# A change to a kernel

A Trainium2 kernel in Tile. Each change is traced through the code before it is run; then its result is given, and at the end why.

## The inputs

From the reference program:

~~~python
kernel_name = 'mk_gps_d1_gnn_r16_032e58'
~~~

The reference program's inputs, by name, type and shape:

~~~text
x: float32 [3125, 256]
src: int32 [103125]
dst: int32 [103125]
edge_type_8: int32 [103125]
L0_gnn_weights: float32 [3, 8, 256, 256]
L0_gnn_roots: float32 [3, 256, 256]
L0_gnn_biases: float32 [3, 256]
L0_mix_W_qkv: float32 [256, 384]
L0_mix_W_out: float32 [128, 256]
L0_mix_b_out: float32 [256]
L0_ffn_Wr: float32 [256, 8]
L0_ffn_br: float32 [8]
L0_ffn_ln_g: float32 [8, 256]
L0_ffn_ln_b: float32 [8, 256]
L0_ffn_W1: float32 [8, 256, 1024]
L0_ffn_b1: float32 [8, 1024]
L0_ffn_W2: float32 [8, 1024, 256]
L0_ffn_b2: float32 [8, 256]
~~~

## The kernel

This version passes the check below. Parts that the changes do not touch are left out, as marked.

~~~python
import math
from contextlib import ExitStack
import concourse.bass as bass
import concourse.tile as tile
from concourse import mybir
from concourse.bass import ds
from concourse._compat import with_exitstack
F32 = mybir.dt.float32
F16 = mybir.dt.float16
F8 = mybir.dt.float8e4
BF16 = mybir.dt.bfloat16
I32 = mybir.dt.int32
U32 = mybir.dt.uint32
AF = mybir.ActivationFunctionType
OP = mybir.AluOpType
AX = mybir.AxisListType
PSUM = bass.MemoryType.PSUM
DRAM = bass.MemoryType.DRAM
N, D, E, R, L = 3125, 256, 103125, 8, 3
P = 128
NB = (N + P - 1) // P
LAST = N - (NB - 1) * P
NPAD = NB * P
NT = (E + P - 1) // P
PAD_DST = NPAD - 1
NE, H = 8, 1024
HEADS, DH = 4, 32
EPS = 1e-5
# ... lines 29 to 44 stand in the diff
    return k * (max(n, 128) / 2.4 + 3)
def windows():
    nrand = E - N
    edge = []
    for j in range(NB + 1):
        n = min(j * P, N)
        p = n / N
        edge.append((n * E / N, 4.5 * math.sqrt(nrand * p * (1 - p))))
    span = []
    for j in range(NB):
        a = edge[j][0] - edge[j][1]
        z = edge[j + 1][0] + edge[j + 1][1]
        ta = max(0, math.floor(a / P))
        tb = min(NT, math.ceil(z / P))
        if j == NB - 1:
            tb = NT
        span.append((ta, tb))
    return span
def phase_plan(i):
    n, k, o = PHASES[i]
    if o is None:
        b0 = sum(p[0] for p in PHASES[:i])
        pairs = 2 * sum(rows_of(b) for b in range(b0, b0 + n))
        o = (pairs + NE * (P - 1)) // P
    return n, k, o
@with_exitstack
# ... lines 71 to 86 stand in the diff
    Yf = dram.tile([NPAD * R, D], F32, name="Yf")
# ... lines 88 to 93 stand in the diff
    wq2 = dram.tile([NE, P, A2], F16, name="wq2")
    plan = [phase_plan(i) for i in range(len(PHASES))]
    nslot = [(NE * k + o) * P for _, k, o in plan]
    xg = [dram.tile([n, 2 * D], F16, name=f"xg{i}") for i, n in enumerate(nslot)]
    yg = [dram.tile([n, D], F32, name=f"yg{i}") for i, n in enumerate(nslot)]
    Ht = dram.tile([NB, P, 4 * P], F16, name="Ht")
    Cd = [dram.tile([P, NC, R * P], F8, name=f"Cd{s}") for s in range(NB)]
    cp = ctx.enter_context(tc.tile_pool(name="cp", bufs=1))
    wp = ctx.enter_context(tc.tile_pool(name="wp", bufs=2))
    banks = {}
    def psum(**bufs):
# ... lines 105 to 107 left out
        banks["pool"] = banks["open"].enter_context(tc.tile_pool(name="psum", bufs=1, space=PSUM))
        banks["bufs"] = dict(bufs, ps=8 - sum(bufs.values()))
    def ptile(shape, dt=F32, kind="ps"):
        kind = kind if kind in banks["bufs"] else "ps"
        return banks["pool"].tile(shape, dt, name=kind, tag=kind, bufs=banks["bufs"][kind])
    psum(tf=7)
    iota = cp.tile([P, P], F32, name="iota")
    iota16 = cp.tile([P, P], F16, name="iota16")
    ident = cp.tile([P, P], F32, name="ident")
    ident16 = cp.tile([P, P], F16, name="ident16")
    before = cp.tile([P, P], BF16, name="before")
    diff_i = cp.tile([P, P], I32, name="diff_i")
    nc.gpsimd.iota(diff_i, pattern=[[1, P]], base=0, channel_multiplier=-1)
    nc.vector.tensor_scalar(ident16, diff_i, 0.0, None, op0=OP.is_equal)
    iota_i = cp.tile([P, P], I32, name="iota_i")
    nc.gpsimd.iota(iota_i, pattern=[[1, P]], base=0, channel_multiplier=0)
    nc.gpsimd.tensor_copy(iota, iota_i)
    nc.gpsimd.tensor_copy(iota16, iota_i)
# ... lines 126 to 131 left out
    ones_row = ones[0:1, :]
    ones_col = ones[:, 0:1]
    def rsqrt(var, n, dst):
        v = wp.tile([P, 8], F32, name="rs_v")[:, :n]
        nc.vector.tensor_scalar(v, var, EPS, None, op0=OP.add)
        i = wp.tile([P, 8], I32, name="rs_i")[:, :n]
        nc.vector.tensor_scalar(i, v.bitcast(I32), 1, None, op0=OP.arith_shift_right)
        nc.vector.tensor_scalar(i, i, -1.0, float(0x5F3759DF), op0=OP.mult, op1=OP.add)
        q = i.bitcast(F32)
        for it in range(3):
            z = wp.tile([P, 8], F32, name="rs_z")[:, :n]
            nc.vector.tensor_mul(z, q, q)
            nc.vector.tensor_mul(z, z, v)
            nc.vector.tensor_scalar(z, z, -0.5, 1.5, op0=OP.mult, op1=OP.add)
            nc.vector.tensor_mul(dst if it == 2 else q, q, z)
    def stats(src, mv):
        st = wp.tile([P, 6], F32, name="bn_st")
        nc.vector.bn_stats(st, src)
        nc.vector.bn_aggr(mv, st)
    def halves(hi, lo, src):
        nc.vector.tensor_copy(hi, src)
        nc.vector.tensor_sub(lo, src, hi)
    bad = cp.tile([P, 1], F32, name="bad")
    mxg = cp.tile([P, L + 1], F32, name="mxg")
    nc.gpsimd.memset(mxg, 0.0)
    mxw = cp.tile([P, L], F32, name="mxw")
    nc.gpsimd.memset(mxg[:, 0:1], D ** 0.5)
    def guard(src, ax=AX.X, col=L):
        m = wp.tile([P, 1], F32, name="gm")
        nc.vector.tensor_reduce(m, src, ax, OP.max, apply_absolute_value=True)
        nc.vector.tensor_tensor(mxg[:, col:col + 1], m, mxg[:, col:col + 1], op=OP.max)
    mid = ExitStack()
    mc = mid.enter_context(tc.tile_pool(name="mc", bufs=1))
# ... lines 165 to 171 stand in the diff
    gwp = early.enter_context(tc.tile_pool(name="gwp", bufs=1))
    yp = early.enter_context(tc.tile_pool(name="yp", bufs=2))
# ... lines 174 to 179 stand in the diff
        for r in range(0, R, 2):
            for k in range(2):
                st = gwp.tile([P, 2 * D], F32, name="gst", bufs=3)
                nc.sync.dma_start(st.rearrange("p (r c) -> p r c", r=2), gw[l, r:r + 2, k * P:(k + 1) * P, :].rearrange("r p c -> p r c"))
                hi = t[:, 0, k, r * D:(r + 2) * D]
                nc.scalar.activation(hi, st, AF.Copy, scale=SW)
                nc.vector.scalar_tensor_tensor(t[:, 1, k, r * D:(r + 2) * D], st, SW, hi, op0=OP.mult, op1=OP.subtract)
# ... lines 187 to 190 left out
        nc.sync.dma_start(st.rearrange("p (k c) -> p k c", k=2), groot[l].rearrange("(k p) c -> p k c", p=P))
        halves(rt[:, 0].rearrange("p k c -> p (k c)"), rt[:, 1].rearrange("p k c -> p (k c)"), st)
        yield 0, 800
    def guard_w(l):
        guard(rootw[l][:, 0], AX.XY)
        guard(W[l][:, 0], AX.XY)
        mw = wp.tile([P, 4], F32, name="mw")
        for c in range(4):
            pt = ptile([P, 512])
            for k in range(2):
                ab = gwp.tile([P, 512], F32, name="gst", bufs=3)
                aw = ab.bitcast(F16)[:, :512]
                nc.scalar.activation(aw, W[l][:, 0, k, c * 512:(c + 1) * 512], AF.Abs, scale=1.0 / SW)
                nc.tensor.matmul(pt, ones16, aw, start=(k == 0), stop=(k == 1))
            nc.vector.tensor_reduce(mw[:, c:c + 1], pt, AX.X, OP.max)
            yield mm_ns(512, 2), 610
        nc.vector.tensor_reduce(mxw[:, l:l + 1], mw, AX.X, OP.max)
        yield 0, 100
    THREE = ((0, 0), (0, 1), (1, 0))
    def transform(ht, b, l, keep=None):
        ys = yp.tile([P, R, 2, D], F16, name="ys")
        for c in range(4):
            pt = ptile([P, 512], kind="tf")
# ... lines 214 to 219 left out
            hi = ys[:, 2 * c:2 * c + 2, 0, :]
            p3 = pt.rearrange("p (r d) -> p r d", r=2)
            nc.scalar.activation(hi, p3, AF.Copy, scale=1.0 / SW)
            nc.vector.scalar_tensor_tensor(ys[:, 2 * c:2 * c + 2, 1, :], p3, 1.0 / SW, hi, op0=OP.mult, op1=OP.subtract)
            yield mm_ns(512, 6), 610
        nc.sync.dma_start(Y[l][b * P * R:(b + 1) * P * R].rearrange("(p r) c -> p (r c)", r=R), ys.rearrange("p r a d -> p (r a d)"))
        if keep is not None:
            keep.append(ys)
# ... lines 228 to 230 left out
    def root_term(ht, b, l, kind="tf"):
        pt = ptile([P, D], kind=kind)
# ... lines 233 to 237 left out
        nc.vector.tensor_add(rootS[:, b, :], pt, bias_bc[:, l, :])
    def turn(hq, ht):
        tp = ptile([P, 4, P], F16, kind="tf")
        hf = hq.rearrange("p a d -> p (a d)")
        for q in range(4):
            nc.tensor.transpose(tp[:, q, :], hf[:, q * P:(q + 1) * P], ident16)
        nc.scalar.activation(ht.rearrange("p a k c -> p (a k) c"), tp.rearrange("p q c -> p q c"), AF.Copy)
    def edges(ed):
        st_ = ed.tile([P, NT], I32, name="st_")
        tt_ = ed.tile([P, NT], I32, name="tt_")
        dt_ = ed.tile([P, NT], I32, name="dt_")
        nc.sync.dma_start(st_, src_t)
        nc.sync.dma_start(tt_, typ_t)
        nc.sync.dma_start(dt_, dst_t)
        nc.gpsimd.tensor_scalar(gidx, st_, R, None, op0=OP.mult)
# ... lines 253 to 260 stand in the diff
        nc.gpsimd.tensor_copy(src_f[:, 0:2, :], sh)
        nc.gpsimd.tensor_scalar(src_f[:, 0:2, :], src_f[:, 0:2, :], 1.0, None, op0=OP.add)
        nc.gpsimd.tensor_copy(src_f[:, 2, :], tt_[:, :TD])
        nc.gpsimd.tensor_scalar(src_f[:, 2, :], src_f[:, 2, :], float(HP), None, op0=OP.mult)
        viol = ed.tile([P, NT], F32, name="viol")
        low = ed.tile([P, NT], F32, name="low")
        t = 0
        while t < NT:
            js = [j for j, (a, z) in enumerate(span) if a <= t < z]
            u = t
            while u < NT and [j for j, (a, z) in enumerate(span) if a <= u < z] == js:
                u += 1
            lo, hi = js[0] * P, (js[-1] + 1) * P
            nc.gpsimd.tensor_scalar(low[:, t:u], df[:, t:u], float(lo), None, op0=OP.is_lt)
            nc.gpsimd.tensor_scalar(viol[:, t:u], df[:, t:u], float(hi), None, op0=OP.is_ge)
# ... lines 276 to 281 stand in the diff
    groups = [(b, min(2, NB - b)) for b in range(0, NB, 2)]
    xs_ = {}
    def load_x(g):
        b0, nb = groups[g]
        t = ed.tile([P, 2, D], F32, name="x0", bufs=4)
        if b0 + nb == NB:
# ... lines 288 to 294 left out
    first = load_w(0)
    for _ in range(2):
        next(first)
    load_x(1)
    for _ in first:
        pass
    load_x(2)
    nc.sync.dma_start(bias_bc, bass.AP(tensor=gbias.tensor, offset=gbias.offset, ap=[[0, P], [D, L], [1, D]]))
    nc.gpsimd.tensor_scalar(ident, diff_i, 0.0, None, op0=OP.is_equal)
    nc.gpsimd.tensor_scalar(before, diff_i, 0.0, None, op0=OP.is_gt)
    edges(ed)
    def first_rows(g):
# ... lines 307 to 309 left out
        xg_ = xs_.pop(g)
        mv = wp.tile([P, 2, 2], F32, name="mv0")
        for i in range(nb):
            stats(xg_[:, i, :], mv[:, i, :])
        rs = wp.tile([P, 2], F32, name="rs0")
        rsqrt(mv[:, :nb, 1], nb, rs[:, :nb])
        hts = []
        for i in range(nb):
            b = b0 + i
            xn = wp.tile([P, D], F32, name="xn")
            nc.vector.tensor_scalar(xn, xg_[:, i, :], mv[:, i, 0:1], rs[:, i:i + 1], op0=OP.subtract, op1=OP.mult)
            nc.sync.dma_start(Hs[b * P:(b + 1) * P], xn)
            hq = wp.tile([P, 2, D], F16, name="hq")
            nc.scalar.activation(hq[:, 0], xn, AF.Copy)
            nc.vector.tensor_sub(hq[:, 1], xn, hq[:, 0])
            ht = ed.tile([P, 2, 2, P], F16, name="ht0", bufs=5)
            turn(hq, ht)
            nc.sync.dma_start(Ht[b], ht.rearrange("p a k c -> p (a k c)"))
            hts.append((b, ht))
# ... lines 329 to 336 left out
    psum(acc=2, tf=3)
    def mix(mp):
# ... lines 339 to 377 left out
        pt = ptile([P, 512])
# ... lines 379 to 385 left out
        for b in range(NB):
# ... lines 387 to 400 left out
            v1 = mp.tile([P, P + 2], F32, name="v1", bufs=2)
# ... lines 402 to 415 left out
        pt = ptile([P, 512])
# ... lines 417 to 420 left out
        pt = ptile([P, 512])
# ... lines 422 to 425 left out
        pt = ptile([P, 512])
# ... lines 427 to 429 left out
        nc.vector.tensor_scalar(pf, pt, SW, None, op0=OP.mult)
# ... lines 431 to 469 left out
    def after(ins, others, how="Sync"):
        for o in others:
            tc.add_manual_dep(ins, o.name, mybir.DependencyInfo(getattr(mybir.DependencyClass, how), mybir.DependencyReason.DATA), reason="rows in DRAM")
    def prep(pp):
        for e in range(NE):
            for k in range(2):
                wt = pp.tile([P, H], F32, name="wt")
                ld = nc.sync.dma_start(wt, w1[e, k * P:(k + 1) * P, :])
                after(ld.ins, walked[-1:], "NoSync")
# ... lines 479 to 481 left out
                nc.vector.scalar_tensor_tensor(hl[:, 1, :], wt, gs[:, k, e:e + 1], hl[:, 0, :], op0=OP.mult, op1=OP.subtract)
                yield 250, 550
                nc.sync.dma_start(wq1[e, :, :2 * H].rearrange("p (a k h) -> p a k h", a=2, k=2)[:, :, k, :], hl.bitcast(I32))
                pb = ptile([P, 8])
# ... lines 486 to 491 left out
            nc.sync.dma_start(wq1[e, :, 2 * H:], b1_t[:, e, :].bitcast(I32))
            for k in range(2):
                wt = pp.tile([P, H], F32, name="wt")
                ld = nc.sync.dma_start(wt.rearrange("p (c d) -> p c d", d=D), w2[e, k * 512:(k + 1) * 512, :].rearrange("(c p) d -> p c d", p=P))
                after(ld.ins, walked[-1:], "NoSync")
                yield 250, 550
                hl = pp.tile([P, 2, H], F16, name="hl")
                nc.scalar.activation(hl[:, 0, :], wt, AF.Copy, scale=WS)
                nc.vector.scalar_tensor_tensor(hl[:, 1, :], wt, WS, hl[:, 0, :], op0=OP.mult, op1=OP.subtract)
# ... lines 501 to 505 left out
    nc.gpsimd.tensor_scalar(iq, iota[:, :NQ], 2.0, None, op0=OP.add)
    ip1 = cp.tile([P, P], F16, name="ip1")
    nc.gpsimd.tensor_scalar(ip1, iota, 1.0, None, op0=OP.add)
    counted = []
    def counts(kp):
        itd = kp.tile([P, R * HP], F16, name="itd")
        nc.gpsimd.tensor_copy(itd[:, :P], iota)
        for i in range(2):
            w = P << i
            nc.gpsimd.tensor_scalar(itd[:, w:2 * w], itd[:, :w], float(w), None, op0=OP.add)
        csum = kp.tile([P, NC, NB, 2], F32, name="csum")
        rkm = kp.tile([P, NC], F32, name="rkm")
        TM = max(tb - ta for ta, tb in span[:NC])
# ... lines 519 to 527 stand in the diff
            nc.vector.tensor_mul(sv, sv, src_f[:, 0, ta:tb])
            hf = row("hf_")
            nc.vector.tensor_scalar(hf, dl, float(HP), None, op0=OP.is_ge)
            td = row("td", F16)
            nc.vector.scalar_tensor_tensor(td, hf, -float(HP), dl, op0=OP.mult, op1=OP.add)
            nc.vector.tensor_add(td, src_f[:, 2, ta:tb], td)
            bv = row("bv")
            nc.vector.scalar_tensor_tensor(bv, sv, 2.0, hf, op0=OP.mult, op1=OP.add)
            qa = kp.tile([P, TM, 2, NQ], F16, name="qa")[:, :n]
            oh = qa[:, :, 0, :2 * NB].bitcast(BF16)
            nc.vector.tensor_tensor(oh, iq[:, None, :2 * NB].to_broadcast([P, n, 2 * NB]), bv[:, :, None].to_broadcast([P, n, 2 * NB]), op=OP.is_equal)
            rk = row("rk_")
# ... lines 540 to 542 left out
            for t0 in range(0, n, 10):
                m = min(10, n - t0)
                for t in range(t0, t0 + m):
# ... lines 546 to 549 left out
                pr = ptile([P, 10, 2 * NB])
                nc.tensor.matmul(pr[:, :m], before, oh[:, t0:t0 + m], start=True, stop=False)
                nc.tensor.matmul(pr[:, :m], onesb, cum[:, t0:t0 + m], start=False, stop=True)
                yield mm_ns(500, 2), 0
                for t in range(t0, t0 + m):
                    scr = kp.tile([P, 2 * NB], F32, name="scr_", bufs=2)
                    nc.vector.scalar_tensor_tensor(scr, pr[:, t - t0], 1.0, oh[:, t], op0=OP.mult, op1=OP.mult, accum_out=rk[:, t:t + 1])
                    if t % 5 == 4:
                        yield 0, 480
            h2 = row("h2")
            nc.vector.tensor_scalar(h2, sv, float(b + 1), None, op0=OP.is_equal)
            nc.vector.scalar_tensor_tensor(h2, rk, float(P), h2, op0=OP.is_ge, op1=OP.mult)
            nc.vector.scalar_tensor_tensor(rk, h2, -float(P), rk, op0=OP.mult, op1=OP.add)
            nc.vector.tensor_reduce(rkm[:, b:b + 1], rk, AX.X, OP.max)
            nc.vector.scalar_tensor_tensor(bv, h2, float(2 * NB - 2 * b), bv, op0=OP.mult, op1=OP.add)
            q3 = qa[:, :, 0, :]
            nc.vector.tensor_tensor(q3, iq[:, None, :].to_broadcast([P, n, NQ]), bv[:, :, None].to_broadcast([P, n, NQ]), op=OP.is_equal)
            yield 0, 2500
            nc.vector.tensor_tensor(qa[:, :, 1, :], q3, td[:, :, None].to_broadcast([P, n, NQ]), op=OP.mult)
            yield 0, 1900
            nc.vector.tensor_tensor(qa[:, :, 0, :], q3, src_f[:, 1, ta:tb, None].to_broadcast([P, n, NQ]), op=OP.mult)
            yield 0, 1900
            sl = ptile([P, 2, NQ])
            for t in range(n):
                ol = kp.tile([P, P], F16, name="ol", bufs=4)
                nc.vector.tensor_scalar(ol, iota16, rk[:, t:t + 1], None, op0=OP.is_equal)
# ... lines 576 to 581 left out
            for s in range(NB):
                c8 = kp.tile([P, R, 2, HP], F8, name="c8", bufs=3)
                for w in range(2):
                    qs = [2 * s + w] + ([2 * NB + w] if s == b else [])
                    pt = ptile([P, 512])
                    for i, q in enumerate(qs):
                        os_ = kp.tile([P, P], F16, name="os_", bufs=3)
                        nc.vector.tensor_scalar(os_, ip1, sf[:, 0, q:q + 1], None, op0=OP.is_equal)
                        od = kp.tile([P, R * HP], F16, name="od", bufs=3)
                        nc.vector.tensor_scalar(od, itd, sf[:, 1, q:q + 1], None, op0=OP.is_equal)
                        nc.tensor.matmul(pt, os_, od, start=(i == 0), stop=(i == len(qs) - 1))
                    nc.scalar.activation(c8[:, :, w, :], pt.rearrange("p (r d) -> p r d", r=R), AF.Copy, accum_out=csum[:, b, s, w:w + 1], saturate=False)
                nc.sync.dma_start(Cd[s][:, b, :], c8.rearrange("p r w d -> p (r w d)"))
                yield mm_ns(512, 2), 850
            counted.append(b)
        fl_ = kp.tile([P, 2], F32, name="fl_")
        nc.vector.tensor_reduce(fl_[:, 0:1], rkm, AX.X, OP.max)
        nc.vector.tensor_scalar(fl_[:, 0:1], fl_[:, 0:1], float(P), None, op0=OP.is_ge)
        nc.vector.tensor_reduce(fl_[:, 1:2], csum.rearrange("p b s w -> p (b s w)"), AX.X, OP.max)
        nc.vector.tensor_scalar(fl_[:, 1:2], fl_[:, 1:2], 16.0, None, op0=OP.is_gt)
        nc.vector.tensor_tensor(bad, bad, fl_[:, 0:1], op=OP.max)
        nc.vector.tensor_tensor(bad, bad, fl_[:, 1:2], op=OP.max)
# ... lines 604 to 607 left out
    def clear_rows():
        for ph, t in enumerate(xg):
            v = t.rearrange("(n p) c -> p n c", p=P)
            n = v.shape[1]
            for i in range(0, n, 8):
                m = min(8, n - i)
                cl = nc.sync.dma_start(v[:, i:i + m], zt[:, None, :].to_broadcast([P, m, 2 * D]))
                after(cl.ins, walked[-1:], "NoSync")
                cleared.setdefault(ph, []).append(cl.ins)
                yield 0, 0, 3000
    acc, accS, begun = {}, {}, set()
    msgs = {1: [], 2: []}
    def dense(dp, l, s, b0, b1, ys=None):
        if ys is None:
            ys = dp.tile([P, R, 2, D], F16, name="yr", bufs=2)
            nc.sync.dma_start(ys.rearrange("p r a d -> p (r a d)"), Y[l][s * P * R:(s + 1) * P * R].rearrange("(p r) c -> p (r c)", r=R))
        cs = dp.tile([P, NC, R * P], F8, name="cs", bufs=2)
        nc.sync.dma_start(cs[:, b0:b1, :], Cd[s][:, b0:b1, :])
        if l not in accS:
            accS[l] = mc.tile([P, NC, D], F32, name="accS", bufs=2)
        yield 0, 0
        for b in range(b0, b1):
            pt = ptile([P, D])
            for r in range(R):
                for a in range(2):
                    nc.tensor.matmul(pt, cs[:, b, r * P:(r + 1) * P], ys[:, r, a, :], start=(r == 0 and a == 0), stop=(r == R - 1 and a == 1))
            if (l, b) not in begun:
                begun.add((l, b))
                nc.vector.tensor_copy(accS[l][:, b, :], pt)
# ... lines 637 to 655 stand in the diff
        yield 0, 1000
        ht = yp.tile([P, 2, 2, P], F16, name="ht")
        turn(hq, ht)
        guard(hq[:, 0], col=l + 1)
        yield mm_ns(P, 4), 350
        keep = []
        yield from transform(ht, j, l + 1, keep)
        if dp is not None and ND[l + 1]:
            yield from dense(dp, l + 1, j, 0, ND[l + 1], keep[0])
        msgs[l + 1].append(j)
    class Lane(list):
        def __init__(self, jobs=(), most=1000, every=0, ahead=0):
            super().__init__(jobs)
            self.most, self.every, self.ahead = most, every, ahead
    class Flow:
        def __init__(self, *lanes, rate=1.0):
            self.first = Lane(most=3, ahead=AHEAD // 2)
            self.lanes = (self.first,) + lanes
            self.rate, self.n, self.pe, self.dve, self.dma = rate, 0, 0.0, 0.0, 0.0
        def step(self, pe, dve, quiet=False):
            self.pe = min(self.pe + 1037.0 * self.rate - pe, 3000.0)
            self.dve = min(self.dve + 1037.0 * self.rate - dve, 3000.0)
            self.dma = min(self.dma + 1037.0 * self.rate - 400.0, 3000.0)
            self.n += 1
            for lane in self.lanes[:1] if quiet else self.lanes:
                n = 0
                force = lane.every and self.n % lane.every == 0
                while lane and n < lane.most and (force or min(self.pe, self.dve, self.dma) > 0):
                    n += 1
                    force = False
                    try:
                        if lane.ahead:
                            with tc.high_priority(offset=lane.ahead):
                                c = next(lane[0])
                        else:
                            c = next(lane[0])
                    except StopIteration:
                        lane.pop(0)
                        continue
                    if c is None:
                        break
                    self.pe -= max(c[0], 20.0)
                    self.dve -= c[1]
                    if len(c) > 2:
                        self.dma -= c[2]
        def drain(self):
            for lane in self.lanes:
                while lane:
# ... lines 704 to 733 stand in the diff
    dp = lk.enter_context(tc.tile_pool(name="dp", bufs=1))
    def mix_job():
        with tc.tile_pool(name="mp", bufs=1) as mp:
            yield from mix(mp)
    def dense_job():
        left = [(s, b0) for b0 in range(0, ND[1], DG) for s in range(NB)]
        while left:
            ready = [(s, b0) for s, b0 in left if s in msgs[1] and len(counted) >= min(b0 + DG, ND[1])]
            if not ready:
                yield None
                continue
            left.remove(ready[0])
            s, b0 = ready[0]
            yield from dense(dp, 1, s, b0, min(b0 + DG, ND[1]))
# ... lines 748 to 754 stand in the diff
        for f in lane:
            if f not in rest:
                for _ in f:
                    pass
    def dense_rest():
        yield from dj
        for b in range(ND[1]):
            yield from finish(b, 1, dp)
    for _ in load_w(2):
        pass
# ... lines 765 to 771 stand in the diff
    early.close()
    l3p = ExitStack()
    ep = l3p.enter_context(tc.tile_pool(name="ep", bufs=2))
    posi = ep.tile([P, NB, 2], I32, name="posi", bufs=1)
    wsel = ep.tile([P, NB, 2], F32, name="wsel", bufs=1)
    picks = ep.tile([P, NB, 2, NE], F32, name="picks", bufs=1)
    ranks = ep.tile([P, NB, NE], F32, name="ranks", bufs=1)
    nt_max = max(o for _, _, o in plan)
    e128 = ep.tile([P, NE], F32, name="e128", bufs=1)
    nc.vector.tensor_scalar(e128, iota8, float(P), None, op0=OP.mult)
    e256 = ep.tile([P, NE], F32, name="e256", bufs=1)
    nc.vector.tensor_scalar(e256, iota8, float(2 * P), None, op0=OP.mult)
    tnum = ep.tile([1, nt_max, NE], F32, name="tnum", bufs=1)
    nc.vector.tensor_copy(tnum, iota[0:1, :nt_max, None].to_broadcast([1, nt_max, NE]))
    def route(x1, mm, res):
# ... lines 787 to 790 left out
        nc.vector.tensor_scalar(vv[:, 1:2], mv[:, 1:2], EPS, None, op0=OP.add)
# ... lines 792 to 796 left out
        nc.vector.tensor_scalar(xa, x1, mv[:, 0:1], rs[:, 0:1], op0=OP.subtract, op1=OP.mult)
        yield 200, 2700
        tp = ptile([P, 2, P], kind="tf")
# ... lines 800 to 802 left out
        nc.scalar.activation(xt, tp, AF.Copy)
        xb = ep.tile([P, D], F32, name="xb")
        nc.vector.tensor_scalar(xb, xa, rs[:, 1:2], None, op0=OP.mult)
        xq = ep.tile([P, 2, D], F16, name="xq", bufs=max(n for n, _, _ in plan) + 2)
        nc.scalar.activation(xq[:, 0, :], xa, AF.Copy, scale=rs[:, 1:2])
        nc.vector.tensor_sub(xq[:, 1, :], xb, xq[:, 0, :])
        yield 200, 1300
        lp = ptile([P, 2 * NE], kind="tf")
# ... lines 811 to 835 left out
        tp = ptile([P, 2, P], kind="tf")
# ... lines 837 to 840 left out
        tp = ptile([P, 2, P], kind="tf")
# ... lines 842 to 869 left out
        pt = ptile([P, 512])
# ... lines 871 to 894 left out
    for i, (n, _, _) in enumerate(plan):
        phase_of += [i] * n
    cnt, eid, rowsq = {}, {}, {}
    def place(b, ph, res):
        r = rows_of(b)
        mm = picks[:, b]
# ... lines 901 to 903 left out
        rp = ptile([P, 2 * NE], kind="tf")
# ... lines 905 to 916 left out
    def close_phase(ph):
# ... lines 918 to 923 left out
        if ot:
            ni = ep.tile([P, NE], I32, name="ni")
            nc.vector.tensor_scalar(ni, cnt[ph], float(P - 1 - w), 0.0, op0=OP.add, op1=OP.max)
# ... lines 927 to 930 left out
            for i, d in enumerate((1, 2, 4)):
# ... lines 932 to 934 left out
            nc.vector.tensor_scalar(far, far, float(P), float(NE * w - w), op0=OP.mult, op1=OP.add)
            nc.vector.tensor_scalar(tot, cum[:, 3, 2 * NE - 1:], float(ot), None, op0=OP.is_gt)
            yield 0, 1200
            le = ep.tile([1, nt_max, NE], F32, name="le")[:, :ot, :]
            nc.vector.tensor_tensor(le, tnum[:, :ot, :], cum[0:1, 3, None, NE:].to_broadcast([1, ot, NE]), op=OP.is_ge)
            ef = ep.tile([1, nt_max], F32, name="ef")[:, :ot]
            nc.vector.tensor_reduce(ef, le, AX.X, OP.add)
            ei = ep.tile([1, nt_max], I32, name="ei")
            nc.vector.tensor_scalar(ei[:, :ot], ef, float(NE - 1), None, op0=OP.min)
            eid[ph] = ei
            if kt:
                nc.vector.tensor_sub(far, far, base)
                sel = ep.tile([P, NB, NE], F32, name="sel")[:, :nb, :]
                nc.vector.tensor_scalar(sel, rk, float(w), None, op0=OP.is_ge)
                nc.vector.tensor_mul(sel, sel, far[:, None, :].to_broadcast([P, nb, NE]))
# ... lines 950 to 952 left out
        else:
            nc.vector.tensor_reduce(tot, cnt[ph], AX.X, OP.max)
            nc.vector.tensor_scalar(tot, tot, float(w), None, op0=OP.is_gt)
        nc.vector.tensor_tensor(bad, bad, tot, op=OP.max)
        yield 0, 900
        nc.vector.tensor_add(rk, rk, base[:, None, :].to_broadcast([P, nb, NE]))
        pf = ep.tile([P, NB, 2], F32, name="pf")[:, :nb, :]
        for k in range(2):
            pk = picks[:, b0:b0 + nb, k, :]
            nc.vector.tensor_mul(pk, pk, rk)
            nc.vector.tensor_reduce(pf[:, :, k], pk, AX.X, OP.add)
        nc.vector.tensor_scalar(posi[:, b0:b0 + nb, :], pf, float(nslot[ph] - 1), None, op0=OP.min)
        for _ in range(3):
            yield None
        for b in range(b0, b0 + nb):
            r = rows_of(b)
            xq = rowsq[ph].pop(0)
            for k in range(2):
                with tc.high_priority(offset=2 * AHEAD):
                    sc = nc.gpsimd.indirect_dma_start(out=xg[ph], out_offset=bass.IndirectOffsetOnAxis(ap=posi[:r, b, k:k + 1], axis=0),
                                                 in_=xq[:r].rearrange("p a d -> p (a d)"), in_offset=None)
                after(sc.ins, cleared[ph])
                for o in scat.get(ph, []):
                    tc.declare_no_dep(sc.ins, o, reason="other rows")
                scat.setdefault(ph, []).append(sc.ins)
# ... lines 978 to 985 stand in the diff
        nc.scalar.activation(sg, z, AF.Tanh, scale=0.5)
        yield 0, 1300
        nc.vector.scalar_tensor_tensor(x1, sg, 0.5, x1, op0=OP.mult, op1=OP.add)
        res = {}
        yield from route(x1, picks[:, j], res)
        yield from place(j, ph, res)
        yield from gate(res["th"], picks[:, j], wsel[:, j, :], x1, res)
        if j == NB - 1 or phase_of[j + 1] != ph:
            yield from close_phase(ph)
            moe_q.append(ph)
    def moe(ph):
# ... lines 997 to 1000 left out
        def weights(t):
            e, _, m = tiles[t]
            if not m:
                e = nc.values_load(eid[ph][0:1, e:e + 1], engines=(mybir.EngineType.SP,), min_val=0, max_val=NE - 1,
                                   skip_runtime_bounds_check_because="a count of at most NE - 1")
            return load_expert(e)
        def rows(t):
            _, r0, m = tiles[t]
# ... lines 1009 to 1011 left out
            after(ld.ins, scat[ph])
# ... lines 1013 to 1015 left out
        for _ in range(8):
# ... lines 1017 to 1019 left out
        for t in range(n + 1):
            if t + 1 < n:
                ws.append(weights(t + 1))
                xss.append(rows(t + 1))
                yield 0, 0, 6500
            if t < n:
                a1, a2 = ws.pop(0)
                xs = xss.pop(0)
# ... lines 1028 to 1040 left out
        for _ in range(5):
# ... lines 1042 to 1069 left out
    psum(acc=2, tf=2)
    flow = Flow(Lane([moe_job()]))
    flow.first.extend(finish3(j, 2) for j in range(ND[2]))
    edge_loop(2, finish3, flow)
    flow.drain()
# ... lines 1075 to 1080 left out
    nc.vector.scalar_tensor_tensor(bad, okm, 0.5, bad, op0=OP.is_lt, op1=OP.max)
# ... lines 1082 to 1087 left out
    def general():
        with tc.tile_pool(name="lw", bufs=1) as lw, tc.tile_pool(name="lp", bufs=2) as lp:
            hmt = lw.tile([P, P], F32, name="hmt")
            nc.vector.tensor_scalar(hmt, diff_i, 0.0, None, op0=OP.is_lt)
            for l in range(L):
# ... lines 1093 to 1151 left out
                if l < L - 1:
                    with tc.For_i(0, NB, 1) as b:
                        ab = lp.tile([P, D], F32, name="ab")
                        nc.sync.dma_start(ab, Ag[ds(b * P, P)])
                        nc.vector.tensor_scalar(ab, ab, 0.0, None, op0=OP.max)
                        nc.sync.dma_start(Hs[ds(b * P, P)], ab)
            def block(b, r):
                ab = lp.tile([P, D], F32, name="ab")
                nc.sync.dma_start(ab, Ag[ds(b * P, P)])
                xb = lp.tile([P, D], F32, name="xb_")
                nc.sync.dma_start(xb, Xm[ds(b * P, P)])
                sg = lp.tile([P, D], F32, name="sg_")
                nc.scalar.activation(sg, ab, AF.Tanh, scale=0.5)
                nc.vector.scalar_tensor_tensor(xb, sg, 0.5, xb, op0=OP.mult, op1=OP.add)
                res = {}
                mm = lp.tile([P, 2, NE], F32, name="mm")
                for _ in route(xb, mm, res):
                    pass
                wv = lp.tile([P, 2], F32, name="wv")
                for _ in gate(res["th"], mm, wv, xb, res):
# ... lines 1172 to 1179 left out
                for e in range(NE):
# ... lines 1181 to 1184 left out
                    nc.vector.scalar_tensor_tensor(xb, yw, res["we"][:, e:e + 1], xb, op0=OP.mult, op1=OP.add)
                nc.sync.dma_start(out[ds(b * P, r)], xb[:r])
# ... lines 1187 to 1193 left out
    with tc.If(flag > 0):
        with tc.tile_pool(name="ep2", bufs=2) as ep:
            psum()
            general()
            banks["open"].close()
_OUTS = [((N, D), "float32")]
def kernel(**inputs):
    import numpy as np
    import concourse.bacc as bacc
# ... lines 1203 to 1213 stand in the diff
        ("gbias", v["L0_gnn_biases"]),
        ("w_qkv", v["L0_mix_W_qkv"]),
        ("w_qt", v["L0_mix_W_qkv"][:, :P].T),
        ("w_out", v["L0_mix_W_out"]),
        ("b_out", v["L0_mix_b_out"]),
        ("wr", v["L0_ffn_Wr"].reshape(2, P, NE).transpose(1, 0, 2)),
        ("br", v["L0_ffn_br"]),
        ("lng", v["L0_ffn_ln_g"].T.reshape(2, P, NE).transpose(1, 0, 2)),
        ("lnb", v["L0_ffn_ln_b"].T.reshape(2, P, NE).transpose(1, 0, 2)),
        ("w1", v["L0_ffn_W1"]),
        ("b1", v["L0_ffn_b1"].reshape(NE, 8, P).transpose(2, 0, 1)),
# ... lines 1225 to 1229 left out
    for name, a in feeds:
        a = np.ascontiguousarray(a)
        arrays[f"in_{name}_dram"] = a
        args.append(nc.dram_tensor(f"in_{name}_dram", a.shape, mybir.dt.from_np(a.dtype), kind="ExternalInput").ap())
    for i, (shape, dtype) in enumerate(_OUTS):
        args.append(nc.dram_tensor(f"out_{i}_dram", shape, mybir.dt.from_np(np.dtype(dtype)), kind="ExternalOutput").ap())
# ... lines 1236 to 1239 left out
~~~

## The check

Each version is built for the chip and then run in the instruction-level simulator with its race detector on. The run must end, and the outputs must be finite and agree with the reference within bounds. A version can fail by a data race, a semaphore race, a deadlock, NaN or inf, wrong values, a read of memory that it has not written, or a refusal by the build. The simulator fills memory that was never written with NaN and refuses most reads of bytes that still belong to an earlier tile. Tile gives a tile its slot at its first write; tiles of one tag take their slots in the order in which the code first writes them, while other ready work may be reordered; a deadlock over slots is found when the kernel is built. The race detector takes semaphore waits and drains, with what follows from them, as order. Queue order serves between TensorE's matmuls and transposes, except in the row-tile case below; on another engine it does not order a compute instruction's write after an earlier compute instruction's read, whatever the distance. It also counts as data races, when nothing orders them, two engines on one PSUM bank and 32-partition quadrant, reads included; two matmuls from different row tiles of one tiling mode into one bank and quadrant; and two Pool instructions in which different Q7 cores both read or both write the same 16 partitions, the cores being counted from each operand's start partition. A wait on an engine's compute instruction covers its earlier compute instructions. Most reads of SBUF or PSUM bytes last written under another tensor's name are refused, padding included.

## Change 1, to the kernel above

~~~diff
--- before.py
+++ after.py
@@ -29,16 +29,17 @@
 WS = 256.0
 SW = 64.0
 BIG = 60000.0
-ND = (0, 5, 6)
-DG = 3
+ND = (0, 6, 7)
+DG = 2
 AHEAD = 4000
 QUIET = 12
 NC = max(ND)
-PHASES = [(6, 2, 4), (5, 2, 3), (4, 2, 2), (5, 2, 3), (5, 2, 3)]
+PHASES = [(7, 2, 6), (5, 2, 3), (4, 2, 2), (5, 2, 3), (4, 2, 2)]
 TS = 2 * P
 HP = P // 2
+GS = 29
+CUTS = (6, 11, 15, 20, 23)
 GB = 14
-GL = (14, 14, 14)
 def rows_of(b):
     return P if b < NB - 1 else LAST
 def mm_ns(n, k=1):
@@ -71,16 +72,23 @@
 def gnn_moe_kernel(
     ctx: ExitStack,
     tc: tile.TileContext,
-    x, src_t, dst_t, typ_t, gw, groot, gbias,
+    x, src_t, dst_t, nxt_t, typ_t, gw, groot, gbias,
     w_qkv, w_qt, w_out, b_out, wr, br, lng, lnb, w1, b1, w2, b2, out,
 ):
     nc = tc.nc
     span = windows()
-    poff = []
-    npair = 0
-    for ta, tb in span:
-        poff.append(npair)
-        npair += tb - ta
+    begin = [0]
+    for c in CUTS:
+        z = span[c][1] - 1
+        n = -(-(z - begin[-1]) // GS)
+        begin += [begin[-1] + (z - begin[-1]) * (i + 1) // n for i in range(n)]
+    ends = [z + 1 for z in begin[1:]] + [NT]
+    begin[-1] = span[NB - 1][0]
+    NG = len(begin)
+    goff = [0]
+    for g in range(NG):
+        goff.append(goff[-1] + ends[g] - begin[g])
+    last_group = [min(g for g in range(NG) if ends[g] >= tb) for _, tb in span]
     TD = span[NC - 1][1]
     dram = ctx.enter_context(tc.tile_pool(name="dram", bufs=1, space=DRAM))
     Y = [dram.tile([NPAD * R, 2 * D], F16, name=f"Y{i}") for i in range(3)]
@@ -88,6 +96,7 @@
     Hs = dram.tile([NPAD, D], F32, name="Hs")
     Xm = dram.tile([NPAD, D], F32, name="Xm")
     Ag = dram.tile([NPAD, D], F32, name="Ag")
+    Sm = [dram.tile([NPAD, D], F32, name=f"Sm{i}") for i in range(L)]
     A1 = 2 * H + 8
     A2 = 2 * 8 * D
     wq1 = dram.tile([NE, P, A1], I32, name="wq1")
@@ -165,7 +174,8 @@
     sp = mid.enter_context(tc.tile_pool(name="sp", bufs=8))
     gp = mid.enter_context(tc.tile_pool(name="gp", bufs=GB))
     gidx = cp.tile([P, NT], I32, name="gidx")
-    dloc = mc.tile([P, npair], F32, name="dloc")
+    gloc = mc.tile([P, goff[-1]], F32, name="gloc")
+    row0 = mc.tile([1, NG], I32, name="row0")
     rootS = mc.tile([P, NB, D], F32, name="rootS")
     bias_bc = mc.tile([P, L, D], F32, name="bias_bc")
     early = ExitStack()
@@ -174,6 +184,7 @@
     cbp = early.enter_context(tc.tile_pool(name="cbp", bufs=1))
     W, rootw = {}, {}
     src_f = cbp.tile([P, 3, TD], F32, name="src_f")
+    dst_f = cbp.tile([P, TD], F32, name="dst_f")
     def load_w(l):
         t = gwp.tile([P, 2, 2, R * D], F16, name="gwt")
         W[l] = t
@@ -253,8 +264,19 @@
         nc.gpsimd.tensor_tensor(gidx, gidx, tt_, op=OP.add)
         df = ed.tile([P, NT], F32, name="df")
         nc.gpsimd.tensor_copy(df, dt_)
-        for j, (ta, tb) in enumerate(span):
-            nc.gpsimd.tensor_scalar(dloc[:, poff[j]:poff[j] + tb - ta], df[:, ta:tb], float(-j * P), None, op0=OP.add)
+        nc.gpsimd.tensor_copy(dst_f, df[:, :TD])
+        first = ed.tile([1, NG], F32, name="first")
+        for g in range(1, NG - 1):
+            nc.gpsimd.tensor_copy(first[:, g:g + 1], df[0:1, begin[g]:begin[g] + 1])
+        nc.gpsimd.memset(first[:, 0:1], 0.0)
+        nc.gpsimd.memset(first[:, NG - 1:], float((NB - 1) * P))
+        nc.vector.tensor_scalar(row0, first, 1.0, float(NPAD - P + 1), op0=OP.add, op1=OP.min)
+        pt = ptile([P, NG], kind="tf")
+        nc.tensor.matmul(pt, ones_row, first, start=True, stop=True)
+        d0 = ed.tile([P, NG], F32, name="d0")
+        nc.vector.tensor_copy(d0, pt)
+        for g in range(NG):
+            nc.gpsimd.tensor_scalar(gloc[:, goff[g]:goff[g + 1]], df[:, begin[g]:ends[g]], d0[:, g:g + 1], None, op0=OP.subtract)
         sh = ed.tile([P, 2, TD], I32, name="sh")
         nc.vector.tensor_scalar(sh[:, 0, :], st_[:, :TD], 7, None, op0=OP.arith_shift_right)
         nc.vector.tensor_scalar(sh[:, 1, :], st_[:, :TD], P - 1, None, op0=OP.bitwise_and)
@@ -276,6 +298,25 @@
             t = u
         nc.gpsimd.tensor_tensor(viol, viol, low, op=OP.add)
         nc.vector.tensor_reduce(bad, viol, AX.X, OP.max)
+        dn_ = ed.tile([P, NT], I32, name="dn_")
+        nc.sync.dma_start(dn_, nxt_t)
+        nc.gpsimd.tensor_copy(low, dn_)
+        nc.gpsimd.tensor_tensor(low, df, low, op=OP.subtract)
+        vg = ed.tile([P, 3, NG], F32, name="vg")
+        nc.vector.memset(vg, 0.0)
+        nc.vector.tensor_reduce(vg[:, 0, 0:1], low, AX.X, OP.max)
+        nc.vector.tensor_scalar(vg[:, 0, 0:1], vg[:, 0, 0:1], 0.0, None, op0=OP.is_gt)
+        nc.vector.tensor_scalar(vg[:, 0, 1:2], d0[:, NG - 2:NG - 1], float((NB - 2) * P), None, op0=OP.is_lt)
+        for g in range(NG - 1):
+            nc.vector.tensor_reduce(vg[:, 1, g:g + 1], gloc[:, goff[g]:goff[g + 1]], AX.X, OP.max)
+            nc.gpsimd.tensor_copy(vg[:, 2, g:g + 1], gloc[:, goff[g]:goff[g] + 1])
+        nc.vector.tensor_scalar(vg[:, 1, :NG - 1], vg[:, 1, :NG - 1], float(P), None, op0=OP.is_ge)
+        nc.vector.tensor_scalar(vg[:, 2, 1:NG - 1], vg[:, 2, 1:NG - 1], 0.0, None, op0=OP.is_le)
+        nc.vector.tensor_tensor(vg[:, 2], vg[:, 2], ident16[:, P - 1:].to_broadcast([P, NG]), op=OP.mult)
+        nc.vector.memset(vg[:, 2, 0:1], 0.0)
+        v1 = ed.tile([P, 1], F32, name="v1_")
+        nc.vector.tensor_reduce(v1, vg.rearrange("p a g -> p (a g)"), AX.X, OP.max)
+        nc.vector.tensor_tensor(bad, bad, v1, op=OP.max)
     st0 = ExitStack()
     ed = st0.enter_context(tc.tile_pool(name="ed", bufs=1))
     xr = x[0:(NB - 1) * P].rearrange("(b p) d -> p b d", p=P)
@@ -519,9 +560,10 @@
         for b in range(NC):
             ta, tb = span[b]
             n = tb - ta
-            dl = dloc[:, poff[b]:poff[b] + n]
             def row(name, dt=F32):
                 return kp.tile([P, TM], dt, name=name, bufs=2)[:, :n]
+            dl = row("dl")
+            nc.vector.tensor_scalar(dl, dst_f[:, ta:tb], float(-b * P), None, op0=OP.add)
             sv = row("sv")
             nc.vector.tensor_scalar(sv, dl, 0.0, None, op0=OP.is_ge)
             nc.vector.scalar_tensor_tensor(sv, dl, float(P), sv, op0=OP.is_lt, op1=OP.mult)
@@ -637,19 +679,36 @@
             else:
                 nc.vector.tensor_add(accS[l][:, b, :], accS[l][:, b, :], pt)
             yield mm_ns(256, 16), 340
-    def total(j, l):
+    def close_group(g, l):
+        a = acc.pop(g)
+        hi = wp.tile([P, D], F32, name="hi")
+        nc.scalar.activation(hi, a[:, :D], AF.Copy)
+        nc.vector.tensor_add(hi, hi, a[:, D:])
+        if g:
+            r = nc.values_load(row0[0:1, g:g + 1], engines=(mybir.EngineType.SP,), min_val=1, max_val=NPAD - P + 1,
+                               skip_runtime_bounds_check_because="cut off at the last")
+            nc.sync.dma_start(Sm[l][ds(r, P - 1)], hi[1:])
+        else:
+            nc.sync.dma_start(Sm[l][:P], hi)
+        yield 0, 340
+    def sums(j, l):
+        if j < ND[l]:
+            return accS[l][:, j, :]
+        if j == NB - 1:
+            return acc.pop(NG - 1)
+        z = wp.tile([P, D], F32, name="zl")
+        nc.sync.dma_start(z, Sm[l][j * P:(j + 1) * P])
+        return z
+    def total(j, l, s):
         z = wp.tile([P, D], F32, name="z")
-        if j < ND[l]:
-            nc.vector.tensor_add(z, accS[l][:, j, :], rootS[:, j, :])
-        else:
-            a = acc.pop(j)
-            lo = wp.tile([P, D], F32, name="lo")
-            nc.vector.tensor_add(lo, a[:, D:], rootS[:, j, :])
-            nc.vector.tensor_add(z, a[:, :D], lo)
+        nc.vector.tensor_add(z, s[:, :D], rootS[:, j, :])
+        if j == NB - 1:
+            nc.vector.tensor_add(z, z, s[:, D:])
         return z
     def finish(j, l, dp=None):
+        s_ = sums(j, l)
         yield 0, 0
-        z = total(j, l)
+        z = total(j, l, s_)
         hq = wp.tile([P, 2, D], F16, name="hq")
         nc.scalar.activation(hq[:, 0], z, AF.Relu)
         nc.vector.scalar_tensor_tensor(hq[:, 1], z, 0.0, hq[:, 0], op0=OP.max, op1=OP.subtract)
@@ -704,30 +763,29 @@
                     for _ in lane.pop(0):
                         pass
     def edge_loop(l, on_block, flow):
-        n0 = ND[l]
-        sums = []
-        for t in range(span[n0][0], NT):
+        t0 = span[ND[l]][0]
+        live = range(max(g for g in range(NG) if g == 0 or begin[g] < t0), NG)
+        for t in range(t0, NT):
             with tc.high_priority(offset=AHEAD):
-                g = gp.tile([P, 2 * D], F16, name="g")
-                ga = nc.gpsimd.indirect_dma_start(out=g, out_offset=None, in_=Y[l],
+                ge = gp.tile([P, 2 * D], F16, name="g")
+                ga = nc.gpsimd.indirect_dma_start(out=ge, out_offset=None, in_=Y[l],
                                                   in_offset=bass.IndirectOffsetOnAxis(ap=gidx[:, t:t + 1], axis=0))
                 walked.append(ga.ins)
-                if GL[l] < GB and len(sums) >= GL[l]:
-                    after(ga.ins, [sums[-GL[l]]])
                 n = 0
-                for j, (ta, tb) in enumerate(span):
-                    if j < n0 or not ta <= t < tb:
+                for g in live:
+                    if not begin[g] <= t < ends[g]:
                         continue
-                    if t == ta:
-                        acc[j] = ptile([P, 2 * D], kind="acc")
+                    if t == max(begin[g], t0):
+                        acc[g] = ptile([P, 2 * D], kind="acc")
                     s = sp.tile([P, P], F16, name="s")
-                    c = poff[j] + t - ta
-                    nc.vector.tensor_scalar(s, iota16, dloc[:, c:c + 1], None, op0=OP.is_equal)
-                    mm = nc.tensor.matmul(acc[j], s, g, start=(t == ta), stop=(t == tb - 1))
+                    c = goff[g] + t - begin[g]
+                    nc.vector.tensor_scalar(s, iota16, gloc[:, c:c + 1], None, op0=OP.is_equal)
+                    nc.tensor.matmul(acc[g], s, ge, start=(t == max(begin[g], t0)), stop=(t == ends[g] - 1))
                     n += 1
-                    if t == tb - 1:
-                        flow.first.append(on_block(j, l))
-                sums.append(mm.ins)
+                    if t == ends[g] - 1:
+                        if g < NG - 1:
+                            flow.first.append(close_group(g, l))
+                        flow.first.extend(on_block(j, l) for j in range(ND[l], NB) if last_group[j] == g)
             flow.step(n * mm_ns(512), n * 165, l < L - 1 and t >= NT - QUIET)
     lk = ExitStack()
     kp = lk.enter_context(tc.tile_pool(name="kp", bufs=1))
@@ -748,7 +806,7 @@
     dj = dense_job()
     mj = mix_job()
     cj = counts(kp)
-    rest = [dj, cj]
+    rest = [dj]
     flow = Flow(Lane([guard_w(0), load_w(1), guard_w(1)], 2), Lane([mj], 1), Lane([dj], 1), Lane([cj], 4), Lane([clear_rows()], 1, every=16))
     edge_loop(0, finish, flow)
     for lane in flow.lanes:
@@ -765,7 +823,7 @@
     def prep_job():
         with tc.tile_pool(name="pp", bufs=2) as pp:
             yield from prep(pp)
-    flow = Flow(Lane([cj], 2), Lane([dense_rest(), guard_w(2)], 3), Lane([prep_job()], 1, every=4))
+    flow = Flow(Lane([dense_rest(), guard_w(2)], 3), Lane([prep_job()], 1, every=4))
     edge_loop(1, lambda j, l: finish(j, l, dp), flow)
     flow.drain()
     lk.close()
@@ -978,8 +1036,9 @@
                 yield None
     def finish3(j, l):
         ph = phase_of[j]
+        s_ = sums(j, l)
         yield 0, 0
-        z = total(j, l)
+        z = total(j, l, s_)
         x1 = rootS[:, j, :]
         nc.sync.dma_start(x1, Xm[j * P:(j + 1) * P])
         sg = ep.tile([P, D], F32, name="sg")
@@ -1203,11 +1262,12 @@
     from concourse.bass_utils import run_bass_kernel_spmd
     v = {k: np.asarray(a) for k, a in inputs.items()}
     def edges(a, fill):
-        return np.pad(a, (0, NT * P - E), constant_values=fill).reshape(NT, P).T
+        return np.pad(a, (0, NT * P - len(a)), constant_values=fill).reshape(NT, P).T
     feeds = [
         ("x", v["x"]),
         ("src_t", edges(v["src"], 0)),
         ("dst_t", edges(v["dst"], PAD_DST)),
+        ("nxt_t", edges(v["dst"][1:], PAD_DST)),
         ("typ_t", edges(v["edge_type_8"], 0)),
         ("gw", v["L0_gnn_weights"]),
         ("groot", v["L0_gnn_roots"]),
~~~

### Trace

**Step 1. Hunks in order.**
1. Constants: `ND=(0,6,7)`, `DG=2`, new `PHASES`, `GS`, `CUTS`; `GL` goes. `NC` becomes 7.
2. New argument `nxt_t`; `begin`, `ends`, `goff`, `last_group` replace `poff`.
3. Three DRAM tiles `Sm`.
4. `gloc` and `row0` in `mc` replace `dloc`; `dst_f` in `cbp`.
5. `edges`: `first`, `row0`, one `tf` PSUM tile, `d0`, `gloc`; then the checks `dn_`, `vg`, `v1_`.
6. `counts`: `dl` computed from `dst_f`.
7. `close_group`, `sums`, `total`, `finish`: tags `hi`, `zl`; `lo` goes.
8. `edge_loop` accumulates per group, tag `acc`.
9. `cj` is drained after layer 0 and leaves the layer 1 flow.
10. `finish3` takes `s_`; the host adds the `nxt_t` feed.

**Step 2. Group boundaries by hand.** `span[6][1]`: 896·33 = 29568, plus 4.5·143 = 644, over 128, gives 237, so z = 236 and n = 9: begins 0, 26, 52, 78, 104, 131, 157, 183, 209, 236. Next z = 401, n = 6: 263, 291, 318, 346, 373, 401. Next z = 533, n = 5: 427, 453, 480, 506, 533. Next z = 696, n = 6: 560, 587, 614, 641, 668, 696. Next z = 793, n = 4: 720, 744, 768, 793. There are 31 entries, so `NG` = 31. `begin[30]` is then replaced by `span[24][0]` = 790, while `ends[29]` = 794 and `ends[30]` = 806.

**Step 3. Does every row of `Sm` that is read get written?** Group 0 writes rows 0 to 127. Group 1 starts at tile 26, edge 3328, row about 101, and writes about 102 to 228. Starts are at most 28 tiles apart, about 109 rows, while each group writes 127 rows, so no hole opens. Group 29 starts at tile 768, row about 2979, and writes through about 3106, past 3071. Block 24 does not use `Sm`. Covered.

**Step 4. Are the sums complete?** `ends[g-1] = begin[g]+1`, so both groups take tile `begin[g]`. Row d0 finishes in group g-1 when the tile's last edge is past d0; rows above d0 start in this tile and belong to group g. The write `Sm[l][ds(r, P - 1)]` from `hi[1:]` begins at d0+1, so it keeps row d0 and replaces the partial rows. Rows average 33 edges against 128 per tile. A violation is caught by `is_le` at partition 127, selected by `ident16[:, P - 1:]`. The largest group is 29 tiles counting the shared one, 3712 edges, about 113 rows, under 128; otherwise `bad` sends the run to `general`.

**Step 5. Late starts.** Layer 1: `span[6][0]` = 193, live from group 7 (begin 183, row about 710). Block 6 starts at row 768, inside that window, and its edges are all past tile 193. Layer 2: t0 = 225, live from group 8 (begin 209, row about 811), block 7 starts at 896. `start=(t == max(begin[g], t0))` sets first_mm on the same trip that calls `ptile`. Each `acc` is 512 fp32, one whole bank, so no neighbour's bits are cleared.

**Step 6. Does a block read `Sm` too soon?** `last_group[0]`: tb = 36, `ends[0]` = 27, `ends[1]` = 53, so 1. Block 6: tb = 237 = `ends[8]`. Block 23: 794 = `ends[29]`. Block 24: 806, group 30. The lane is FIFO and `close_group` is appended before the blocks, so the DMA in `sums` is traced after every writer it needs. Tile tracks the DRAM tile accesses and draws RAW, WAR and WAW waits. The overlapping writes of consecutive groups need completion semaphores rather than queue order, as the Trainium skill's DMA page states; they are accesses of one DRAM tile. A register offset names no fixed rows, so the order rests on treating the range as overlapping.

**Step 7. Can `acc` with two slots deadlock?** Groups g and g+1 share one tile, and g+2 opens about 27 tiles later. In layer 2, `acc[8]` opens at 225, `acc[9]` at 236, `acc[10]` at 263. Seven `finish3` jobs stand ahead of `close_group(8, 2)`, and `close_phase` adds 3+14 `yield None` steps, so the close may be traced after the first matmul into `acc[10]`. Does that close need anything behind `acc[10]`? It needs the group 8 matmuls, `hi` and SP. The jobs ahead use `accS`, `tf` and `ep` tiles, none produced by layer 2 groups. `acc` waits for its slot while this other work is ready, so no cycle appears. Group 30 opens at 790, after group 28 ended at 769; groups 29 and 30 fill the two slots.

**Step 8. Operands.** `hi` is copied by ACT from PSUM, then DVE adds `a[:, D:]`: one PSUM input, ordered on the bank through `hi`. `total` on block 24 adds the two PSUM halves in separate instructions. GpSimd's new operands `d0`, `df`, `gloc`, `vg` are SBUF; PSUM `pt` is read by DVE. The matmul uses `ones_row` [1,128] and `first` [1,31]; the tile `ones` is made in left-out lines. Values up to 3072 are exact in fp32. Dynamic bound: 3073+127 = 3200 = `NPAD`, in range.

**Step 9. First writes in `edges`.** `first` columns 1 to 29 come from the loop, 0 and 30 from memsets, before `row0` and the matmul. `vg` is memset whole. `dn_` is full width, since the host pads by `NT * P - len(a)`, giving 806·128 entries. The last real edge minus 3199 is negative, padding gives 0, so `bad` stays clear. The feed order matches the argument order.

**Step 10. `counts` and `dense`.** `dst_f[:, ta:tb]` ends at most at `TD` = 237. `dl` is written before `sv`. `Cd` has seven column blocks, all written once `cj` drains before layer 1, so `dense(dp, 2, j, 0, 7)` finds them. `dense_job` uses b0 = 0, 2, 4. `dj` stays in `rest` and continues in `dense_rest`. The removed `GL` wait was inert: `14 < 14` is false.

**Step 11. Space.** `accS` grows 2 KiB, `cs` 2 KiB, `wp` net 2 KiB, `dst_f` 948 bytes, `xq` 1 KiB; `gloc` holds about 840 columns, fewer than `dloc` with its wide spans. The total cannot be formed from printed lines.

**Step 12. Registers.** About 70 `values_load` calls on SP depend only on `row0`, so they might be scheduled early. `weights` already loads SP registers this way. How many may be live is not printed, so this stays a residual risk.

**Step 13. Weighing.** No certain fault was found. The riskiest access is the register-addressed write to `Sm` beside the static reads of it; it closes through the single tracked tile and the lane order of `flow.first.append(close_group(g, l))` before `flow.first.extend(...)`. Residual risks are SBUF space and SP registers at the build. The forecast is a pass.

Verdict before the run: it passes the check (chance of passing: 75 in 100).

### Result

The version passed the check.

## Why change 1 passed

A near version produced NaN or inf:

~~~text
NonfiniteError: Cd5_82 has 131072 nan elements, 14.285714285714285%
~~~

From that version to this one (the hunks that bear on the fault; 11 others are left out):

~~~diff
--- before.py
+++ after.py
@@ -30,14 +30,15 @@
 SW = 64.0
 BIG = 60000.0
-ND = (0, 5, 7)
-DG = 5
+ND = (0, 6, 7)
+DG = 2
 AHEAD = 4000
 QUIET = 12
 NC = max(ND)
-PHASES = [(7, 2, 6), (6, 2, 4), (5, 2, 3), (4, 2, 2), (3, 1, 4)]
+PHASES = [(7, 2, 6), (5, 2, 3), (4, 2, 2), (5, 2, 3), (4, 2, 2)]
 TS = 2 * P
 HP = P // 2
+GS = 29
+CUTS = (6, 11, 15, 20, 23)
 GB = 14
-GL = (14, 14, 14)
 def rows_of(b):
     return P if b < NB - 1 else LAST
@@ -749,5 +807,5 @@
     mj = mix_job()
     cj = counts(kp)
-    rest = [dj, cj]
+    rest = [dj]
     flow = Flow(Lane([guard_w(0), load_w(1), guard_w(1)], 2), Lane([mj], 1), Lane([dj], 1), Lane([cj], 4), Lane([clear_rows()], 1, every=16))
     edge_loop(0, finish, flow)
@@ -766,5 +824,5 @@
         with tc.tile_pool(name="pp", bufs=2) as pp:
             yield from prep(pp)
-    flow = Flow(Lane([cj], 2), Lane([dense_rest(), guard_w(2)], 3), Lane([prep_job()], 1, every=4))
+    flow = Flow(Lane([dense_rest(), guard_w(2)], 3), Lane([prep_job()], 1, every=4))
     edge_loop(1, lambda j, l: finish(j, l, dp), flow)
     flow.drain()
~~~

The easiest break is `Cd`, read by layer 2's dense work while layer 1 is being traced. `finish` with `dp` runs `dense(dp, l + 1, j, 0, ND[l + 1], keep[0])`, which loads `Cd[s][:, b0:b1, :]`, all seven column blocks. Unlike `dense_job`, it does not test `counted`.

Here `rest = [dj]`, so the loop after `edge_loop(0, finish, flow)` runs `cj` to its end. Every write of `Cd` is then traced before any layer 2 read, and Tile orders each read behind its write.

The near version kept `rest = [dj, cj]` and continued `cj` in layer 1 through `Lane([cj], 2)`. A read traced ahead of the write gets no dependency on it. Its message fits: `Cd5` holds 128·7·1024 = 917504 elements, and 131072 is one block of 128·1024, one seventh. With `ND[1]` = 5, the first block that its layer 1 edge loop finishes is j = 5, which reads `Cd[5]`. The missing block is likely b = 6; the message does not name it.

The rule comes from the code and the check's description: unwritten memory is NaN, and a dependency needs the write traced first. The kernel before the change also had `rest = [dj, cj]`. With `NC` = 6 it had fewer blocks to count, so likely only the pace of its lanes protected it.

On a chip. No chip run of this version is shown, and a pass in the simulator leaves that open.

The trace in hindsight. The forecast was right. Step 10 decided it: "all written once `cj` drains before layer 1, so `dense(dp, 2, j, 0, 7)` finds them". It gave this one line and did not rank it as the riskiest access; step 13 chose `Sm`.

The recount gives 31 groups, starts at most 28 tiles apart, t0 of 193 and 225, 839 columns of `gloc`, and 74 register loads.

The pass settles step 11's space doubt, step 12's register doubt and, in the simulator, step 6's order around the register-addressed `Sm` writes. Steps 8, 11 and 12 rested partly on unprinted lines or totals.

To carry over. When a generator that fills DRAM is carried across phases of a Tile kernel, check that each consumer either tests its progress or is traced after it has been drained, above all when the number of blocks it must fill has grown.
